# A change to a kernel

A Trainium2 kernel in raw Bass. Each change is traced through the code before it is run; then its result is given, and at the end why.

## The inputs

The reference program's inputs, by name, type and shape:

~~~text
x: int32 [8, 1024]
L0_tok_embed_table: float32 [256, 128]
L0_tok_conv_w: float32 [128, 8, 2]
L0_tok_proj_w: float32 [64, 128]
L0_tok_proj_b: float32 [64]
L0_attn_W_ih_0: float32 [256, 64]
L0_attn_W_hh_0: float32 [256, 256]
L0_attn_b_ih_0: float32 [256]
L0_attn_b_hh_0: float32 [256]
L0_attn_W_ih_1: float32 [256, 256]
L0_attn_W_hh_1: float32 [256, 256]
L0_attn_b_ih_1: float32 [256]
L0_attn_b_hh_1: float32 [256]
L0_attn_fc_w: float32 [64, 256]
L0_attn_fc_b: float32 [64]
L0_ffn_attention_mask: float32 [8, 1, 1, 1024]
L0_ffn_wr: float32 [64, 1]
L0_ffn_br: float32 [1]
L0_ffn_w1: float32 [64, 256]
L0_ffn_b1: float32 [256]
L0_ffn_w2: float32 [256, 64]
L0_ffn_b2: float32 [64]
L1_attn_Wk1: float32 [64, 64]
L1_attn_bk1: float32 [64]
L1_attn_Wk2: float32 [64, 64]
L1_attn_bk2: float32 [64]
L1_attn_Wq1: float32 [64, 64]
L1_attn_bq1: float32 [64]
L1_attn_Wq2: float32 [64, 64]
L1_attn_bq2: float32 [64]
L1_attn_Wv: float32 [64, 64]
L1_attn_bv: float32 [64]
L1_attn_ln_w: float32 [64]
L1_attn_ln_b: float32 [64]
L1_attn_Wo: float32 [64, 64]
L1_attn_bo: float32 [64]
L1_ffn_Wg: float32 [64, 8]
L1_ffn_bg: float32 [8]
L1_ffn_bias: float32 [8]
L1_ffn_W1: float32 [8, 64, 128]
L1_ffn_b1: float32 [8, 128]
L1_ffn_W2: float32 [8, 128, 64]
L1_ffn_b2: float32 [8, 64]
~~~

## The kernel

This version passes the check below. Parts that the changes do not touch are left out, as marked.

~~~python
from contextlib import ExitStack
import numpy as np
import concourse.bass as bass
from concourse import mybir
ALU = mybir.AluOpType
ACT = mybir.ActivationFunctionType
F32 = mybir.dt.float32
F16 = mybir.dt.float16
BF16 = mybir.dt.bfloat16
I32 = mybir.dt.int32
AX = mybir.AxisListType
P = 128
KEEP = 511
B, T = 8, 1024
# ... lines 15 to 18 left out
NT = B * TT
# ... lines 20 to 22 left out
RINGS = (128, 256)
LATE = U + 1
OFF = 2 * U + 2
EPS = 1e-5
MAGIC = 1.5 * 2.0 ** 23
W_FF1, W_KQ1, W_V, W_G, W_E1, W_WR, W_END = W_AT = 0, 256, 384, 448, 456, 1480, 1481
S_L0, S_L1, S_FC, S_TAB, S_PROJ, S_FF1, S_KQ1, S_V, S_G, S_E1, S_WR, S_END = range(12)
OPEN = 1
UNIT = 128
SUBS = 4 * (T // UNIT - 1)
PERIOD, LEAD = 32, 33
ROWS = 65
class Room:
    def __init__(self, sb, name, n):
        self.n = n
        self.cur, self.xc, self.sq, self.nrm = (sb(f"{name}_{i}", [P, n, D]) for i in ("cur", "xc", "sq", "nrm"))
        self.xs = sb(f"{name}_xs", [P, n, 2, D], F16)
        self.stat = sb(f"{name}_stat", [P, 5, n])
    def each(self, i):
# ... lines 42 to 50 stand in the diff
    def __call__(self, ins):
        ins.then_inc(self.sem, 1)
        self.n += 1
        at = self.base + self.n
        self.eng.wait_ge(self.sem, at if self.i is None else self.i * self.per + at)
    def loop(self, i, per):
        self.base, self.n, self.i, self.per = self.base + self.n, 0, i, per
    def end(self, count):
        assert self.n == self.per, (self.n, self.per)
        self.base, self.n, self.i = self.base + self.per * count, 0, None
def build(nc, a, out, kept):
    with ExitStack() as ctx:
        def sb(name, shape, dt=F32):
            return ctx.enter_context(nc.sbuf_tensor(name, shape, dt))
        def sem(name):
            return ctx.enter_context(nc.semaphore(name))
        banks = [ctx.enter_context(nc.psum_tensor(f"bank{2 * i}{2 * i + 1}", [P, 1024], F32)) for i in range(4)]
        bank = [banks[i // 2][:, i % 2 * 512:i % 2 * 512 + 512] for i in range(8)]
        P_CONV, P_PROJ, P_TURN = bank[6][:, 0:2 * P], bank[6][:, 2 * P:3 * P], bank[6].bitcast(F16)[:, 6 * P:8 * P]
        M_TURN, M_ALL = bank[7][:, 0:P], bank[7][:, P:P + 8]
        O_SUM, O_TURN, O_WR = bank[7][:, 0:P], bank[7].bitcast(F16)[:, 2 * P:4 * P], bank[7][:, 2 * P:2 * P + NT]
# ... lines 72 to 79 left out
        eye16 = sb("eye16", [P, P], F16)
        wx = [sb(f"wx{i}", [P, W_END], F16) for i in range(2)]
# ... lines 82 to 93 left out
        scl = sb("scl", [P, S_END])
        inv = sb("inv", [P, S_END])
        stat = sb("stat", [P, 8, 8])
# ... lines 97 to 106 left out
        s_mxt, s_mxd, s_mxa = (sem(f"largest_weights_{n}") for n in ("turned", "diagonal", "spread"))
        s_tab = sem("table_summed")
        s_tabw = sem("blank_cleared")
        s_tabr = sem("table_split")
        s_prep = sem("weights_ready")
        s_bias = sem("biases_split")
        s_prep1 = sem("later_weights_ready")
        s_relo = sem("relu_low")
        s_wide = sem("wide_constants")
        s_pinit = sem("pool_constants")
        s_oh = sem("onehot_ready")
        s_conv = sem("conv_summed")
        s_relu = sem("conv_relu")
        s_proj = sem("proj_summed")
        prep, done = Signals(sem, "prepared"), Signals(sem, "output")
        s_nrm = sem("normalised")
        s_xc, s_sq, s_var, s_rstd, s_xh, s_xs, s_tr, s_xt = (
            sem(n) for n in ("centred", "squared", "variance", "rstd", "norm_high", "norm_split", "norm_turned", "norm_copied"))
        s_part = [sem("part0_ready"), sem("part1_ready")]
        s_sum = [sem("sum0_ready"), sem("sum1_ready")]
        s_hi = [sem("state0_high"), sem("state1_high")]
# ... lines 128 to 133 stand in the diff
            sem(n) for n in ("ff_hidden", "ff_gelu", "ff_summed", "ff_copied", "ff_turned", "ff_kept", "router_summed"))
        s_wr, s_wt, s_wtc, s_wall, s_kept, s_enough, s_digit = (
            sem(n) for n in ("router_ready", "router_turned", "router_copied", "router_spread", "router_kept",
                             "enough_above", "digit_counted"))
        s_thr, s_thr_all, s_above, s_rank8 = (
            sem(n) for n in ("threshold", "threshold_spread", "above_ready", "places_counted"))
        s_kq, s_kqg, s_ph, s_th, s_thr_r, s_v, s_vr = (
            sem(n) for n in ("kq_hidden", "kq_gelu", "kq_phase", "kq_tanh", "phase_kept", "values_summed", "values_kept"))
        s_abs, s_phk, s_phi, s_s, s_sm, s_k, s_kt, s_st, s_mem, s_att, s_rt = (
            sem(n) for n in ("phases_absolute", "key_phasors", "phasors", "scores", "scores_masked", "keys_turned",
                             "keys_copied", "memory_added", "memory_summed", "attention_summed", "attention_kept"))
        s_half, s_half_kept = sem("last_half_turned"), sem("last_half_kept")
        s_row_b, s_row_k, s_bvc = sem("norm_row_spread"), sem("norm_row_kept"), sem("value_bias_centred")
        s_lnb = sem("norm_bias_spread")
        s_wo, s_sd, s_rs, s_wor, s_wadd = (sem(n) for n in ("att_projected", "att_variance", "att_rstd", "att_scaled",
                                                            "att_row_added"))
        s_gt, s_lg, s_rank, s_lm, s_ex, s_wgt, s_wgt_t, s_wgt_c, s_wgt_out, s_wgt_rows = (
            sem(n) for n in ("gates_summed", "gates_biased", "gates_compared", "gates_shifted", "gates_exp",
                             "weights_ready_for_turn", "weights_turned", "weights_copied", "weights_in_dram",
# ... lines 153 to 182 left out
        big = lo_space[:, 0:W_END]
# ... lines 184 to 196 left out
        bproj = tmp("bproj", [P, D])
# ... lines 198 to 200 left out
        relu0 = [tmp(f"relu0_{i}", [P, 2, 4, P], F16) for i in ("hi", "lo")]
        relu = [tmp(f"relu_{i}", [P, 2, P], F16) for i in ("hi", "lo")]
        wproj16 = [tmp(f"wproj_{i}", [P, D], F16) for i in ("hi", "lo")]
        inv_proj = tmp("inv_proj", [P, 1])
        most = tmp("most", [P, 9])
# ... lines 206 to 208 left out
        prep_room, done_room = Room(tmp, "prepare", 2), Room(tmp, "output", 2)
        h_f = [tmp(f"h{l}_f", [P, 2, KH, B]) for l in range(2)]
        loads = [
# ... lines 212 to 215 left out
            [(bproj[:, :], a["proj_b"].partition_broadcast(P)),
             (fcb[:, :], a["fc_b"].partition_broadcast(P)), (eye16[:, :], a["eye16"])],
            [(brec[0:ROWS, :, :].rearrange("p a h -> p (a h)"), a["brec"].partition_broadcast(ROWS)),
             (bsum[0:ROWS, B_O:B_O + 2 * D], a["bov"].partition_broadcast(ROWS))],
            [(big[:, :], a["wx"]), (gate_bias[:, :], a["gb"].partition_broadcast(P)),
# ... lines 221 to 233 left out
        def norm_high(act, n, k):
            act.wait_ge(s_nrm, n + 1)
            act.wait_ge(s_tr, OPEN + k)
            act.activation(xs[:, :, 0, :], nrm[:, :, :], ACT.Copy).then_inc(s_xh, 1)
        def norm_low(dve, k):
            dve.wait_ge(s_xh, k + 1)
            dve.tensor_tensor(xs[:, :, 1, :], nrm[:, :, :], xs[:, :, 0, :], ALU.subtract).then_inc(s_xs, 1)
        def norm_turn(pe, dst, k):
            pe.wait_ge(s_xs, OPEN + k + 1)
            pe.wait_ge(s_xt, OPEN + k)
            for t in range(TT):
                mm = pe.transpose(dst.bitcast(F16)[:, t * P:(t + 1) * P],
                                  xs[:, t, :, :].rearrange("p a d -> p (a d)"), eye16[:, :])
            mm.then_inc(s_tr, 1)
        def norm_copy(act, dst, src, k):
            act.wait_ge(s_tr, OPEN + k + 1)
            act.activation(dst, src.bitcast(F16)[:, 0:T], ACT.Copy).then_inc(s_xt, 1)
        def mean_of(dve, link, r, total):
            link(dve.reduce_sum(total, r.cur[:, :, :], AX.X))
        def centre(dve, r, g, total):
            dve.scalar_tensor_tensor(r.xc[:, :, :], total.unsqueeze(2).to_broadcast([P, r.n, D]), -1.0 / D,
                                     r.cur[:, :, :], ALU.mult, ALU.add).then_inc(g.centred, 1)
        def square(act, r, g, k):
            act.wait_ge(g.centred, k + 1)
            act.activation(r.sq[:, :, :], r.xc[:, :, :], ACT.Square, scale=D ** -0.5).then_inc(g.squared, 1)
        def variance(dve, r, g, k):
            dve.wait_ge(g.squared, k + 1)
            dve.reduce_sum(r.stat[:, 2, :], r.sq[:, :, :], AX.X).then_inc(g.variance, 1)
        def root(pool, link, r, g, k):
            pool.wait_ge(g.variance, k + 1)
            link(pool.tensor_scalar(r.stat[:, 3, :], r.stat[:, 2, :], EPS, None, ALU.add))
            pool.tensor_tensor(r.stat[:, 4, :], r.stat[:, 3, :], nhalf[:, 0:r.n], ALU.pow).then_inc(g.rstd, 1)
        def scale(dve, r, g, k):
            dve.wait_ge(g.rstd, k + 1)
            dve.tensor_tensor(r.nrm[:, :, :], r.xc[:, :, :], r.each(4), ALU.mult).then_inc(g.normal, 1)
        def high_of(act, r, g, k, turned):
            act.wait_ge(g.normal, k + 1)
            if turned:
                act.wait_ge(g.turned, turned)
            act.activation(r.xs[:, :, 0, :], r.nrm[:, :, :], ACT.Copy).then_inc(g.high, 1)
        def low_of(dve, r, g, k):
            dve.wait_ge(g.high, k + 1)
            dve.tensor_tensor(r.xs[:, :, 1, :], r.nrm[:, :, :], r.xs[:, :, 0, :], ALU.subtract).then_inc(g.split, 1)
        def turn(pe, r, g, k, dst):
            pe.wait_ge(g.split, k + 1)
            for t in range(r.n):
                mm = pe.transpose(dst[:, t * P:(t + 1) * P], r.xs[:, t, :, :].rearrange("p a d -> p (a d)"),
                                  eye16[:, :])
            mm.then_inc(g.turned, 1)
        def turned_to(act, g, k, dst, src, n):
            act.wait_ge(g.turned, k + 1)
            act.activation(dst, src.rearrange("p (b t) -> p b t", b=n), ACT.Copy).then_inc(g.copied, 1)
        def rows_of(x, n):
            return x.unsqueeze(1).to_broadcast([P, n, D])
        by_tile = res[:, :, 0:D].rearrange("p (b t) d -> p b t d", t=TT)
        total = res[:, :, D].rearrange("p (b t) -> p b t", t=TT)
        xt_by = xt[:, :].rearrange("p (b t) -> p b t", b=B)
        pair = lambda x: x.rearrange("p (b d) -> p b d", d=D)
        def place(m):
            return m // 4, 2 * (m % 4)
        def one_hot(dve, m, c):
            if not 0 <= m < SUBS:
                return
            b, v = c // 2, c % 2
            if c == 0:
                dve.wait_ge(s_ids[m % 4], 16 * (m // 4 + 1))
                if m >= 2:
                    dve.wait_ge(s_conv, m + 1)
            ins = dve.tensor_scalar(onehot[:, m % 2, v, b, :], ids[:, m % 4, b, :], vid[:, v:v + 1], None,
# ... lines 303 to 322 stand in the diff
                for c in (2 * (o - 24), 2 * (o - 24) + 1):
# ... lines 324 to 331 stand in the diff
                             skip_group_check=True)
        def prepare_scalar(act, m, o):
            if not 0 <= m < SUBS:
                return
            j, b0 = place(m + 4)
            if o == 22:
                act.wait_ge(s_conv, m + 3)
                act.activation(relu[0][:, :, :].rearrange("p b t -> p (b t)"), P_CONV, ACT.Relu).then_inc(s_relu, 1)
            elif o == 30:
# ... lines 341 to 347 stand in the diff
                return
            j, b0 = place(m + 4)
            r = prep_room
            if o == 23:
                dve.wait_ge(s_relu, m + 3)
                rectified_low(dve, relu[1][:, :, :].rearrange("p b t -> p (b t)"), P_CONV,
# ... lines 354 to 364 stand in the diff
            elif o == 31:
                variance(dve, r, prep, m + 2)
            elif o == 33:
                scale(dve, r, prep, m + 2)
            elif o == 35:
                low_of(dve, r, prep, m + 2)
        def rectified_low(dve, low, conv, high):
            dve.scalar_tensor_tensor(low, conv, 0.0, high, ALU.max, ALU.subtract).then_inc(s_relo, 1)
        def output_tensor(pe, m, o):
# ... lines 374 to 380 stand in the diff
                for c in range(turns.index(o), turns.index(o) + turns.count(o)):
# ... lines 382 to 395 stand in the diff
            w, part = ((wfc_hi, 0), (wfc_lo, 0), (wfc_hi, 1))[n // 2]
            return pe.matmul(own[:, q * D:(q + 1) * D], h[1][:, n % 2, at:at + UNIT, part, b], w[:, n % 2, :],
                             start=(n == 0), stop=(n == 5), skip_group_check=True)
        def route(pe, j, b):
            at = b * TT + j
            for part in range(2):
                mm = pe.matmul(O_WR[:, at:at + 1], xt[:, at * P:(at + 1) * P], wx[part][:, W_WR:W_WR + 1],
                               start=(part == 0), stop=(part == 1), skip_group_check=True)
            return mm
        def output_scalar(act, m, o):
# ... lines 406 to 416 stand in the diff
                return
# ... lines 418 to 439 stand in the diff
            pe.transpose(M_TURN[0:n, :], src, eye[:, :]).then_inc(s_mxt, 1)
        def exponents(dve, link, n, k):
            most_of, held, exponent = (stat[0:n, 7, i:i + 1] for i in range(3))
            dve.wait_ge(s_mxt, k)
            link(dve.tensor_reduce(most_of, M_TURN[0:n, :], AX.X, ALU.max))
            link(dve.tensor_scalar(held, most_of, 2.0 ** -100, None, ALU.max))
            link(dve.tensor_scalar(exponent.bitcast(I32), held.bitcast(I32), 0x7F800000, None, ALU.bitwise_and))
            dve.tensor_scalar(mdiag[0:n, 0:n], eye[0:n, 0:n], exponent, None, ALU.mult).then_inc(s_mxd, 1)
        def most_spread(pe, n, k):
            pe.wait_ge(s_mxd, k)
            pe.matmul(M_ALL[:, 0:n], ones32[0:n, :], mdiag[0:n, 0:n], start=True, stop=True).then_inc(s_mxa, 1)
        def scales(dve, link, a, z, k):
            n = z - a
            dve.wait_ge(s_mxa, k)
            link(dve.reciprocal(stat[:, 1, 0:n], M_ALL[:, 0:n]))
            link(dve.tensor_scalar(scl[:, a:z], stat[:, 1, 0:n], 2.0 ** 13, None, ALU.mult))
            dve.tensor_scalar(inv[:, a:z], M_ALL[:, 0:n], 2.0 ** -13, None, ALU.mult).then_inc(s_prep, 1)
        wide_at = (0, 256, 384, 448, 456, 712, 968, 1224, 1480, 1481)
        def wide_most(dve, link, c):
            if c == 0:
                dve.wait_ge(s_w[6], 16 * len(loads[6]))
            if c == 2:
                own = big[:, W_V:W_V + D]
# ... lines 463 to 481 stand in the diff
                    ins.then_inc(s_big, 1)
        def second_layer(dve, link, i):
# ... lines 484 to 491 stand in the diff
        def behind(g):
            return (g + LEAD) // PERIOD, (g + LEAD) % PERIOD
        def add(pe, own, w, h, steps):
            for m in range(KH):
                for k in range(KH):
                    mm = pe.matmul(own[:, m, :], w[:, k, m * P:(m + 1) * P], steps(h, k),
                                   start=False, stop=False, skip_group_check=True)
            return mm
        def rec_tensor(pe, g):
            def low(layer, s):
                if 0 <= s < T:
                    pe.wait_ge(s_lo[layer], OPEN + s)
                    at = (s - 1) % RINGS[layer]
                    add(pe, sums(layer, s // U)[:, :, s % U, :], whh_hi[layer], h[layer],
                        lambda h, k: h[:, k, at, 1, :]).then_inc(s_sum[layer], 1)
                elif s == T and layer == 0:
                    pe.wait_ge(s_lo[layer], OPEN + T)
            def high(layer, s):
                if 0 <= s < T:
                    pe.wait_ge(s_hi[layer], OPEN + s)
                    at = (s - 1) % RINGS[layer]
                    add(pe, sums(layer, s // U)[:, :, s % U, :], whh_hi[layer], h[layer],
# ... lines 514 to 517 left out
                if 0 <= n < T // U:
                    for i in count:
                        piece(pe, n, i)
            u, n = g % U, g // U
            low(0, g - LATE)
            low(1, g - OFF - LATE)
            high(0, g)
            high(1, g - OFF)
            if u == 0:
                if 1 <= n <= T // U:
                    rest_of_high(pe, 0, n - 1)
                filled(n - 2, range(4, 7), before1)
            elif u == 1:
                filled(n - 2, range(7, 14), before1)
            elif u == 2:
                filled(n + 1, range(0, 3), before0)
                if 3 <= n <= T // U + 2:
                    rest_of_high(pe, 1, n - 3)
            else:
                filled(n + 1, range(3, 6), before0)
                filled(n - 1, range(0, 4), before1)
            k, o = behind(g)
            prepare_tensor(pe, k, o)
            prepare_tensor(pe, k - 1, o + PERIOD)
            output_tensor(pe, k - 5, o + PERIOD)
            output_tensor(pe, k - 6, o + 2 * PERIOD)
            if k == 2 and o == 13:
                most_turn(pe, most[:, 0:S_END - S_FF1], S_END - S_FF1, 3)
            elif k == 2 and o == 22:
                most_spread(pe, S_END - S_FF1, 3)
        def rest_of_high(pe, layer, n):
            own = sums(layer, n)
            first = (n * U - 1) % RINGS[layer]
            if first == RINGS[layer] - 1:
                spans = ((0, 1, first), (1, U, 0))
            else:
                spans = ((0, U, first),)
            for a, z, at in spans:
                add(pe, own[:, :, a:z, :], whh_lo[layer], h[layer],
                    lambda h, k: h[:, k, at:at + z - a, 0, :])
        def before0(pe, n, i):
            m, part = i // 3, i % 3
            own = sums(0, n)[:, m, :, :]
            if part == 0:
                pe.matmul(own, bias[:, m * P:(m + 1) * P], ones[:, 0:U * B], start=(m == 0), stop=False,
                          skip_group_check=True)
            else:
                if i == 1 and n * U % UNIT == 0:
                    pe.wait_ge(prep.copied, 2 + 4 * (n * U // UNIT))
# ... lines 567 to 583 left out
        def rec_scalar(act, g, scale):
# ... lines 585 to 602 left out
            prepare_scalar(act, k - 1, o + PERIOD)
            output_scalar(act, k - 5, o + PERIOD)
            output_scalar(act, k - 6, o + 2 * PERIOD)
        def rec_vector(dve, link, g):
# ... lines 607 to 614 left out
            prepare_vector(dve, link, k - 1, o + PERIOD)
            output_vector(dve, link, k - 5, o + PERIOD)
            output_vector(dve, link, k - 6, o + 2 * PERIOD)
# ... lines 618 to 627 left out
            elif k == 3 and o < 20 and o % 10 != 5:
                wide_weights(dve, link, o - (o > 5) - (o > 15))
        def wide_tables(pool, link, c):
            if c == 0:
                pool.wait_ge(s_w[6], 16 * len(loads[6]))
            if c == 0:
                link(pool.tensor_tensor(gate_bias[:, 0:NE], gate_bias[:, 0:NE], gate_bias[:, NE:2 * NE], ALU.add))
            elif c == 1:
                link(pool.tensor_copy(groupb[:, :], group[:, :]))
            elif c == 2:
                link(pool.tensor_copy(trixb[:, :], trix[:, :]))
        def rec_pool(pool, link, g):
            k, o = behind(g)
            if k == 1 and 10 <= o < 13:
                wide_tables(pool, link, o - 10)
            if k == 2 and o == 24:
                pool.wait_ge(s_prep, 4)
                own = bias[0:ROWS, B_V:B_V + D]
# ... lines 646 to 652 stand in the diff
                begin(r, i)
                mean_of(dve, link, r, totals[i])
                centre(dve, r, g, totals[i])
            for i, r in enumerate(halves_of):
                variance(dve, r, g, k + i)
            between()
            for i, r in enumerate(halves_of):
                scale(dve, r, g, k + i)
                after(r, i)
                low_of(dve, r, g, k + i)
        def halves_scalar(act, g, k, dst, banks, turned, between):
            for i, r in enumerate(halves_of):
                square(act, r, g, k + i)
            between()
            for i, r in enumerate(halves_of):
                high_of(act, r, g, k + i, turned)
            for i in range(2):
                turned_to(act, g, k + i, dst[:, 4 * i:4 * i + 4, :], banks[i].bitcast(F16)[:, 0:4 * P], 4)
# ... lines 671 to 687 left out
        xs = tmp("xs", [P, TT, 2, D], F16)
# ... lines 689 to 730 left out
        def _(sp):
            def some_ids(sp, m):
                j, b0 = place(m + 4)
                sp.dma_start(ids[:, m % 4, :, :],
                             a["x"][b0:b0 + 2, j * UNIT - 1:(j + 1) * UNIT].partition_broadcast(P)).then_inc(
                                 s_ids[m % 4], 16)
            for g in range(7):
                for dst, src in loads[g]:
                    sp.dma_start(dst, src).then_inc(s_w[g], 16)
# ... lines 740 to 742 left out
            for m in range(4, SUBS):
# ... lines 744 to 771 left out
        def _(pool):
# ... lines 773 to 780 left out
            pool.memset(stat[:, 5, 7:8], 0.0).then_inc(s_pinit, 1)
# ... lines 782 to 790 left out
            def scale_rows(l):
                own = bias[0:ROWS, l * H:(l + 1) * H]
                pool.tensor_tensor(own, own, scl[0:ROWS, l:l + 1].to_broadcast([ROWS, H]), ALU.mult).then_inc(s_bias, 1)
            pool.wait_ge(s_w[5], 16 * len(loads[5]))
            for l in range(2):
                link(pool.tensor_tensor(bsum[0:ROWS, l * H:(l + 1) * H], brec[0:ROWS, 2 * l, :],
                                        brec[0:ROWS, 2 * l + 1, :], ALU.add))
# ... lines 798 to 802 left out
            for i, r in enumerate(halves_of):
                root(pool, link, r, prep, i)
# ... lines 805 to 808 left out
            for i, r in enumerate(halves_of):
                root(pool, link, r, done, SUBS + i)
            pool.wait_ge(done.copied, SUBS + 2)
            pool.memset(nrmw[:, :, D:D + 1], 0.0).then_inc(s_fcb, 1)
            def second_rstd(b):
                pool.wait_ge(s_var, b + 1)
                link(pool.tensor_scalar(stat[:, 3, :], stat[:, 2, :], EPS, None, ALU.add))
                pool.tensor_tensor(stat[:, 4, :], stat[:, 3, :], nhalf[:, :], ALU.pow).then_inc(s_rstd, 1)
            for b in range(B):
                second_rstd(b)
            def read_rstd(b):
                pool.wait_ge(s_sd, b + 1)
                pool.tensor_tensor(stat[:, 7, :], stat[:, 6, :], nhalf[:, :], ALU.pow).then_inc(s_rs, 1)
            def third_rstd(x):
                pool.wait_ge(s_var, B + x + 1)
                link(pool.tensor_scalar(stat[:, 3, :], stat[:, 2, :], EPS, None, ALU.add))
                pool.tensor_tensor(stat[:, 4, :], stat[:, 3, :], nhalf[:, :], ALU.pow).then_inc(s_rstd, 1)
# ... lines 826 to 842 left out
        def _(act):
# ... lines 844 to 850 left out
            def load_scale(i):
                r = act.alloc_register(f"rescale{i}")
                act.reg_load(r, inv[0:1, i:i + 1].bitcast(I32))
# ... lines 854 to 862 left out
            halves_scalar(act, prep, 0, xr[:, :, 0:UNIT], (bank[4], bank[5]), 0,
# ... lines 864 to 892 left out
            def last_copy():
                for half, (turned, kept) in enumerate(((s_half, s_half_kept), (s_tr, s_xt))):
                    act.wait_ge(turned, 1 if half == 0 else OPEN + B)
# ... lines 896 to 913 left out
            halves_scalar(act, done, SUBS, xt_by[:, :, T - UNIT:T], (bank[5], bank[6]), SUBS, lambda: ff_gelu(0, 0))
# ... lines 915 to 1054 left out
            for n in range(slots):
                b, e = divmod(n, NE)
                y, step = divmod(n + 3, NE)
# ... lines 1058 to 1073 left out
        def _(pe):
# ... lines 1075 to 1087 left out
            most_turn(pe, stat[:, 5, 3:5], 2, 1)
# ... lines 1089 to 1100 left out
            most_turn(pe, stat[:, 5, 0:3], 3, 2)
# ... lines 1102 to 1110 left out
            for i, r in enumerate(halves_of):
                turn(pe, r, prep, i, bank[4 + i].bitcast(F16))
# ... lines 1113 to 1115 left out
            pe.wait_ge(prep.copied, 2)
# ... lines 1117 to 1124 left out
            def on_norm(dst, w0, width, b, half):
                for part in range(2):
                    mm = pe.matmul(dst, wx[part][:, w0:w0 + width], xt[:, bass.ds(b * T + half * 512, 512)],
                                   start=(part == 0), stop=(part == 1), skip_group_check=True)
                return mm
            def on_norm_tokens(bnk, w0, width, b, row=None):
                if row is not None:
                    row_bias(bnk, row)
                for t in range(TT):
                    for part in range(2):
                        mm = pe.matmul(bnk[:, t * width:(t + 1) * width], xt[:, bass.ds(b * T + t * P, P)],
                                       wx[part][:, w0:w0 + width], start=(row is None and part == 0),
# ... lines 1137 to 1210 left out
            for i, r in enumerate(halves_of):
                turn(pe, r, done, SUBS + i, bank[5 + i].bitcast(F16))
            for i in range(2):
                pe.wait_ge(done.copied, SUBS + i + 1)
                for q in range(4):
                    mm = route(pe, T // UNIT - 1, 4 * i + q)
# ... lines 1217 to 1227 left out
            begun, begun_second, summed, prepared, turned = range(5)
            digits = {(0, summed): 0, (1, begun_second): 1, (1, turned): 2, (2, summed): 3, (3, begun): 4,
                      (3, prepared): 5, (4, begun_second): 6, (4, turned): 7}
# ... lines 1231 to 1233 left out
            for b in range(B):
                if 0 < b < B - 1:
                    ff_hidden(b + 1, 0)
                digit_at(b, begun)
# ... lines 1238 to 1244 left out
                digit_at(b, summed)
# ... lines 1246 to 1251 left out
                digit_at(b, turned)
            def last_turn():
                pe.wait_ge(s_xs, OPEN + B)
                pe.wait_ge(s_xt, OPEN + B - 1)
                for half, signal in enumerate((s_half, s_tr)):
                    for t in range(4):
                        mm = pe.transpose(bank[5 + half].bitcast(F16)[:, t * P:(t + 1) * P],
                                          xs[:, half * 4 + t, :, :].rearrange("p a d -> p (a d)"), eye16[:, :])
# ... lines 1260 to 1339 left out
            def gates(x, dst):
# ... lines 1341 to 1343 left out
                on_norm_tokens(dst, W_G, NE, x).then_inc(s_gt, 1)
            def weights_turned(x, dst):
                pe.wait_ge(s_wgt, x + 1)
                pe.transpose(dst, gleft[:, :, :].rearrange("p e t -> p (e t)"), eye[:, :]).then_inc(s_wgt_t, 1)
            def hidden(n):
                b, e = divmod(n, NE)
# ... lines 1350 to 1361 left out
            def second(n):
                b, e = divmod(n, NE)
# ... lines 1364 to 1415 left out
            for n in range(slots):
                b, e = divmod(n, NE)
                y, step = divmod(n + 3, NE)
# ... lines 1419 to 1433 left out
        def _(dve):
# ... lines 1435 to 1444 left out
            link(dve.tensor_reduce(stat[:, 5, 4:5], wproj[:, :], AX.X, ALU.max, apply_absolute_value=True))
# ... lines 1446 to 1450 left out
            dve.tensor_reduce(stat[:, 5, 3:4], bank[0][:, :], AX.X, ALU.max,
                              apply_absolute_value=True).then_inc(s_mx, 1)
# ... lines 1453 to 1457 left out
            hi, lo = (t[:, :, :, :].rearrange("p a b c -> p (a b c)") for t in tab)
            link(dve.tensor_scalar(hi, tables, scl[:, S_TAB:S_TAB + 1], None, ALU.mult))
            dve.scalar_tensor_tensor(lo, tables, scl[:, S_TAB:S_TAB + 1], hi, ALU.mult, ALU.subtract).then_inc(s_tabr, 1)
            link(dve.tensor_scalar(wproj16[0][:, :], wproj[:, :], scl[:, S_PROJ:S_PROJ + 1], None, ALU.mult))
            link(dve.scalar_tensor_tensor(wproj16[1][:, :], wproj[:, :], scl[:, S_PROJ:S_PROJ + 1], wproj16[0][:, :],
                                          ALU.mult, ALU.subtract))
            link(dve.tensor_tensor(inv_proj[:, :], inv[:, S_TAB:S_TAB + 1], inv[:, S_PROJ:S_PROJ + 1], ALU.mult))
            dve.wait_ge(s_w[3], 16 * len(loads[3]))
            link(dve.tensor_reduce(stat[:, 0, 4:5], wih0[:, :], AX.X, ALU.max, apply_absolute_value=True))
            for i in range(3):
                link(dve.tensor_reduce(stat[:, 0, i + 5:i + 6], wrec[:, i, :, :], AX.XY, ALU.max,
                                       apply_absolute_value=True))
            link(dve.tensor_reduce(stat[:, 5, 2:3], wfc[:, :, :], AX.XY, ALU.max, apply_absolute_value=True))
            link(dve.tensor_tensor(stat[:, 5, 0:1], stat[:, 0, 4:5], stat[:, 0, 5:6], ALU.max))
            dve.tensor_tensor(stat[:, 5, 1:2], stat[:, 0, 6:7], stat[:, 0, 7:8], ALU.max).then_inc(s_mx, 1)
# ... lines 1473 to 1478 left out
            link(dve.reduce_sum(stat[0:ROWS, 7, 4:5], own, AX.X))
            dve.scalar_tensor_tensor(own, stat[0:ROWS, 7, 4:5].to_broadcast([ROWS, D]), -1.0 / D, own, ALU.mult,
                                     ALU.add).then_inc(s_bvc, 1)
# ... lines 1482 to 1487 left out
            def split(hi, lo, w, s):
                link(dve.tensor_scalar(hi, w, scl[:, s:s + 1], None, ALU.mult))
                return dve.scalar_tensor_tensor(lo, w, scl[:, s:s + 1], hi, ALU.mult, ALU.subtract)
            link(split(whh_hi[0][:, :, :], whh_lo[0][:, :, :], wrec[:, 0, :, :], S_L0))
            dve.wait_ge(s_w[4], 16 * len(loads[4]))
            def begin(r, i):
                dve.wait_ge(s_proj, i + 1)
                link(dve.scalar_tensor_tensor(r.cur[:, :, :], pair(bank[2 + i][:, 0:4 * D]), inv_proj[:, :],
                                              rows_of(bproj[:, :], 4), ALU.mult, ALU.add))
            def between():
                split(wih0_hi[:, :], wih0_lo[:, :], wih0[:, :], S_L0).then_inc(s_prep, 1)
                lead_in(dve, lambda e, g: rec_vector(e, link, g), -12, -9)
            halves_vector(dve, link, prep, 0, begin, lambda r, i: None, between, [r.stat[:, 0, :] for r in halves_of])
            for i, r in enumerate(halves_of):
                dve.tensor_tensor(by_tile[:, 4 * i:4 * i + 4, 0, :], r.cur[:, :, :], rows_of(fcb[:, :], 4), ALU.add)
# ... lines 1503 to 1506 left out
            def begin(r, i):
                dve.wait_ge(s_fc, SUBS + i + 1)
                link(dve.scalar_tensor_tensor(r.cur[:, :, :], pair(bank[4 + i][:, 0:4 * D]), inv[:, S_FC:S_FC + 1],
                                              by_tile[:, 4 * i:4 * i + 4, tile, :], ALU.mult, ALU.add))
            def after(r, i):
                dve.wait_ge(done.normal, SUBS + i + 1)
                dve.tensor_tensor(by_tile[:, 4 * i:4 * i + 4, tile, :], r.xc[:, :, :], r.nrm[:, :, :], ALU.add)
            halves_vector(dve, link, done, SUBS, begin, after, lambda: None,
                          [total[:, 4 * i:4 * i + 4, tile] for i in range(2)])
            dve.wait_ge(s_rw, SUBS + 2)
            dve.tensor_scalar(wr[:, :], O_WR, inv[:, S_WR:S_WR + 1], column(WR_B), ALU.mult, ALU.add).then_inc(s_wr, 1)
            dve.wait_ge(s_wr, 1)
            def to_float(src, dst):
                link(dve.tensor_scalar(flip, src, 31, -1, ALU.arith_shift_right, ALU.bitwise_xor))
                link(dve.scalar_tensor_tensor(dst, flip, -2 ** 31, src, ALU.bitwise_or, ALU.bitwise_xor))
            for r in range(8):
# ... lines 1523 to 1528 left out
                link(dve.tensor_scalar(junk, wall if r else banks[3][:, :], cand.bitcast(F32), 0.0, ALU.is_ge, ALU.add, accum_out=cnt))
# ... lines 1530 to 1549 left out
            link(dve.tensor_tensor(weigh[:, :], equal_w, above_w, ALU.add))
            def second_in(b):
# ... lines 1552 to 1554 left out
                dve.tensor_tensor(xc2[:, b % 2, :, :], tmp8[:, :, :], res[:, span(b), :], ALU.add).then_inc(s_xc, 1)
            def second_variance(b):
                dve.wait_ge(s_sq, b + 1)
                dve.reduce_sum(stat[:, 2, :], sq[:, :, :], AX.X).then_inc(s_var, 1)
            def second_out(b):
                dve.wait_ge(s_rstd, b + 1)
                dve.tensor_tensor(nrm[:, :, :], xc2[:, b % 2, :, 0:D], spread(stat[:, 4, :]), ALU.mult).then_inc(s_nrm, 1)
                dve.wait_ge(s_nrm, b + 1)
                dve.tensor_tensor(res[:, span(b), :], xc2[:, b % 2, :, :], nrmw[:, :, :], ALU.add)
                norm_low(dve, b)
            def rounded(b):
                own = rph[:, b * T:(b + 1) * T]
                dve.wait_ge(s_th, 2 * b + 2)
                link(dve.tensor_scalar(whole[:, :], own, column(GRID), column(GRID), ALU.add, ALU.subtract))
# ... lines 1569 to 1592 left out
            def memory(b):
# ... lines 1594 to 1597 left out
                for t in range(2, TT):
                    ins = dve.tensor_tensor(mem[:, t, :], mem[:, t - 1, :], bank[4][:, (t - 1) * D:t * D], ALU.add)
# ... lines 1600 to 1602 left out
            def variance_of(b):
                dve.wait_ge(s_wo, b + 1)
                dve.scalar_tensor_tensor(stat[:, 6, :], bank[6][:, 0:TT], 1.0 / D, posr[:, :], ALU.mult,
                                         ALU.add).then_inc(s_sd, 1)
            def add_out(b):
                own, part = res[:, span(b), 0:D], tmp8[:, :, 0:D]
                link(dve.tensor_tensor(own, own, rows(cwb[:, :]), ALU.add))
                dve.wait_ge(s_rs, b + 1)
                dve.tensor_tensor(part, tokens(bank[7][:, :]), spread(stat[:, 7, :]), ALU.mult).then_inc(s_wor, 1)
                dve.wait_ge(s_wor, b + 1)
                link(dve.tensor_tensor(own, own, part, ALU.add))
            dve.tensor_scalar(lnb[:, :], ones32[:, :], column(LN_B), None, ALU.mult).then_inc(s_lnb, 1)
            per = lambda x: x.unsqueeze(2).to_broadcast([P, TT, NE])
            def third_mean(x):
                link(dve.reduce_sum(stat[:, 0, :], res[:, span(x), 0:D], AX.X))
            def third_centre(x):
                dve.wait_ge(s_nrm, B + x)
                dve.scalar_tensor_tensor(xc[:, :, :], spread(stat[:, 0, :]), -1.0 / D, res[:, span(x), 0:D], ALU.mult,
                                         ALU.add).then_inc(s_xc, 1)
            def mean_back(x):
                own = res[:, span(x), :]
                link(dve.scalar_tensor_tensor(own[:, :, 0:D], spread(own[:, :, D]), 1.0 / D, own[:, :, 0:D], ALU.mult,
                                              ALU.add))
            def third_variance(x):
                dve.wait_ge(s_sq, B + x + 1)
                dve.reduce_sum(stat[:, 2, :], sq[:, :, :], AX.X).then_inc(s_var, 1)
            def third_scale(x):
                dve.wait_ge(s_rstd, B + x + 1)
                dve.wait_ge(s_xs, OPEN + B + x)
                dve.tensor_tensor(nrm[:, :, :], xc[:, :, :], spread(stat[:, 4, :]), ALU.mult).then_inc(s_nrm, 1)
            def third_low(x):
                norm_low(dve, B + x)
            def gate_logits(x, src):
# ... lines 1636 to 1638 left out
                dve.scalar_tensor_tensor(lg[:, :, :], src.rearrange("p (t e) -> p t e", t=TT), inv[:, S_G:S_G + 1],
                                         gate_bias[:, 0:NE].unsqueeze(1).to_broadcast([P, TT, NE]), ALU.mult,
                                         ALU.add).then_inc(s_lg, 1)
                dve.wait_ge(s_lg, x + 1)
                link(dve.tensor_reduce(gst[:, 0, :], lg[:, :, :], AX.X, ALU.max))
# ... lines 1644 to 1648 left out
            def gate_rank(x):
                link(dve.reduce_sum(grank[:, :, :], gdiff[:, :, :, :], AX.X))
                link(dve.tensor_scalar(gsel[:, :, :], grank[:, :, :], 1.5, None, ALU.is_lt))
            def gate_weights(x):
                dve.wait_ge(s_ex, x + 1)
                link(dve.tensor_tensor(gc[:, :, :], gex[:, :, :], gsel[:, :, :], ALU.mult))
                link(dve.reduce_sum(gst[:, 1, :], gc[:, :, :], AX.X))
# ... lines 1656 to 1704 left out
            def mult(n):
                b, e = divmod(n, NE)
# ... lines 1707 to 1713 left out
            def add_experts(b):
                dve.wait_ge(s_moet, b + 1)
                own = res[:, span(b), 0:D].rearrange("p (h i) d -> p h i d", h=2)
                dve.tensor_tensor(own, halves(bank[7]), own, ALU.add).then_inc(s_fin, 1)
            for n in range(slots):
                b, e = divmod(n, NE)
                y, step = divmod(n + 3, NE)
# ... lines 1721 to 1750 left out
def lay_out(inp):
# ... lines 1752 to 1759 left out
    wx = np.concatenate([
# ... lines 1761 to 1785 left out
        own = slice(half * D, half * D + D)
# ... lines 1787 to 1789 left out
    a = {
        "x": f("x"),
        "wx": twice(wx), "wih0": twice(f("L0_attn_W_ih_0").T),
# ... lines 1793 to 1810 left out
        "eye16": np.eye(P, dtype=np.float16),
# ... lines 1812 to 1826 left out
~~~

## The check

Each version is built for the chip and then run in the instruction-level simulator with its race detector on. The run must end, and the outputs must be finite and agree with the reference within bounds. A version can fail by a data race, a semaphore race, a deadlock, NaN or inf, wrong values, a read of memory that it has not written, or a refusal by the build. The simulator fills memory that was never written with NaN and refuses most reads of bytes that still belong to an earlier tile.

## Change 1, to the kernel above

~~~diff
--- before.py
+++ after.py
@@ -42,9 +42,9 @@
         return self.stat[:, i, :].unsqueeze(2).to_broadcast([P, self.n, D])
 class Signals:
     def __init__(self, sem, name):
-        (self.centred, self.squared, self.variance, self.rstd, self.normal, self.high, self.split, self.turned,
-         self.copied) = (sem(f"{name}_{n}") for n in (
-             "centred", "squared", "variance", "rstd", "normal", "high", "split", "turned", "copied"))
+        (self.begun, self.summed, self.centred, self.squared, self.variance, self.rstd, self.normal, self.high,
+         self.split, self.turned, self.copied) = (sem(f"{name}_{n}") for n in (
+             "begun", "summed", "centred", "squared", "variance", "rstd", "normal", "high", "split", "turned", "copied"))
 class Chain:
     def __init__(self, eng, sem):
         self.eng, self.sem, self.base, self.n, self.i, self.per = eng, sem, 0, 0, None, 0
@@ -128,6 +128,8 @@
         s_h = [sem("state0_ready"), sem("state1_ready")]
         s_lo = [sem("state0_low"), sem("state1_low")]
         s_big = sem("wide_weights_split")
+        s_widest, s_wide_high = sem("wide_groups_searched"), sem("wide_groups_high")
+        s_late_high = sem("later_weights_high")
         s_fc = sem("fc_summed")
         s_fcb = sem("pool_tail")
         s_ff, s_g, s_y, s_yc, s_yt, s_ytr, s_rw = (
@@ -303,20 +305,21 @@
                                     ALU.is_equal)
             if c == 3:
                 ins.then_inc(s_oh, 1)
+        CONV, OUT_SUMS = (0, 1, 2, 3, 6, 7, 8, 9, 10, 13, 16, 17, 18, 19, 20, 21), (54, 54, 55, 55, 59, 59, 60, 60, 61, 61, 62, 63)
+        def turn_one(pe, r, t, dst):
+            return pe.transpose(dst[:, t * P:(t + 1) * P], r.xs[:, t, :, :].rearrange("p a d -> p (a d)"), eye16[:, :])
         def prepare_tensor(pe, m, o):
             if not 0 <= m < SUBS:
                 return
-            if 4 <= o < 12 or 14 <= o < 22:
-                b, n = (o - 4) // 10, (o - 4) % 10
+            if o in CONV:
+                b, n = divmod(CONV.index(o), 8)
                 v, tap, part = n // 4, n // 2 % 2, n % 2
-                if o == 4:
+                if b == 0 and n == 0:
                     pe.wait_ge(s_oh, m + 2)
-                elif o == 14 and m:
-                    pe.wait_ge(prep.copied, m + 2)
                 mm = pe.matmul(P_CONV[:, b * P:(b + 1) * P], tab[part][:, v, tap, :],
                                onehot[:, m % 2, v, b, tap:tap + P], start=(n == 0), stop=(n == 7),
                                skip_group_check=True)
-                if o == 21:
+                if b == 1 and n == 7:
                     mm.then_inc(s_conv, 1)
             elif 24 <= o < 27:
                 pe.wait_ge(s_relo, m + 3)
@@ -324,8 +327,13 @@
                     mm = project(pe, P_PROJ, [x[:, c // 3, :] for x in relu], c // 3, c % 3)
                 if o == 26:
                     mm.then_inc(s_proj, 1)
-            elif o == 44:
-                turn(pe, prep_room, prep, m + 2, P_TURN)
+            elif o == 36:
+                pe.wait_ge(prep.split, m + 3)
+                if m:
+                    pe.wait_ge(prep.copied, m + 2)
+                turn_one(pe, prep_room, 0, P_TURN)
+            elif o == 37:
+                turn_one(pe, prep_room, 1, P_TURN).then_inc(prep.turned, 1)
         def project(pe, own, x, b, c):
             part, w = ((0, 0), (0, 1), (1, 0))[c]
             return pe.matmul(own[:, b * D:(b + 1) * D], x[part], wproj16[w][:, :], start=(c == 0), stop=(c == 2),
@@ -341,7 +349,7 @@
                 square(act, prep_room, prep, m + 2)
             elif o == 34:
                 high_of(act, prep_room, prep, m + 2, m + 2)
-            elif o == 45:
+            elif o == 38:
                 turned_to(act, prep, m + 2, xr[:, b0:b0 + 2, j * UNIT:(j + 1) * UNIT], P_TURN, 2)
         def prepare_vector(dve, link, m, o):
             if not 0 <= m < SUBS:
@@ -354,11 +362,13 @@
                               relu[0][:, :, :].rearrange("p b t -> p (b t)"))
             elif o == 27:
                 dve.wait_ge(s_proj, m + 3)
-                link(dve.scalar_tensor_tensor(r.cur[:, :, :], pair(P_PROJ), inv_proj[:, :], rows_of(bproj[:, :], 2),
-                                              ALU.mult, ALU.add))
+                dve.scalar_tensor_tensor(r.cur[:, :, :], pair(P_PROJ), inv_proj[:, :], rows_of(bproj[:, :], 2),
+                                         ALU.mult, ALU.add).then_inc(prep.begun, 1)
             elif o == 28:
-                mean_of(dve, link, r, r.stat[:, 0, :])
+                dve.wait_ge(prep.begun, m + 1)
+                dve.reduce_sum(r.stat[:, 0, :], r.cur[:, :, :], AX.X).then_inc(prep.summed, 1)
             elif o == 29:
+                dve.wait_ge(prep.summed, m + 1)
                 centre(dve, r, prep, r.stat[:, 0, :])
             elif o == 30:
                 dve.tensor_tensor(by_tile[:, b0:b0 + 2, j, :], r.cur[:, :, :], rows_of(fcb[:, :], 2), ALU.add)
@@ -374,7 +384,7 @@
             if not 0 <= m < SUBS:
                 return
             j, b0 = place(m)
-            turns = (54, 55, 59, 60, 60, 61, 62, 63, 64, 65, 66, 67)
+            turns = OUT_SUMS
             if o in turns:
                 if o == turns[0]:
                     pe.wait_ge(s_lo[1], OPEN + (j + 1) * UNIT)
@@ -382,14 +392,17 @@
                     mm = output(pe, O_SUM, c // 6, j, b0 + c // 6, c % 6)
                 if o == turns[-1]:
                     mm.then_inc(s_fc, 1)
-            elif o == 77:
-                turn(pe, done_room, done, m, O_TURN)
-            elif o in (79, 80):
-                if o == 79:
+            elif o == 75:
+                pe.wait_ge(done.split, m + 1)
+                turn_one(pe, done_room, 0, O_TURN)
+            elif o == 76:
+                turn_one(pe, done_room, 1, O_TURN).then_inc(done.turned, 1)
+            elif o in (78, 79):
+                if o == 78:
                     pe.wait_ge(done.copied, m + 1)
                     pe.wait_ge(s_big, 1)
-                mm = route(pe, j, b0 + o - 79)
-                if o == 80:
+                mm = route(pe, j, b0 + o - 78)
+                if o == 79:
                     mm.then_inc(s_rw, 1)
         def output(pe, own, q, j, b, n):
             at = j * UNIT % RINGS[1]
@@ -406,11 +419,11 @@
             if not 0 <= m < SUBS:
                 return
             j, b0 = place(m)
-            if o == 71:
+            if o == 69:
                 square(act, done_room, done, m)
-            elif o == 75:
+            elif o == 73:
                 high_of(act, done_room, done, m, m)
-            elif o == 78:
+            elif o == 77:
                 turned_to(act, done, m, xt_by[:, b0:b0 + 2, j * UNIT:(j + 1) * UNIT], O_TURN, 2)
         def output_vector(dve, link, m, o):
             if not 0 <= m < SUBS:
@@ -418,22 +431,24 @@
             j, b0 = place(m)
             r = done_room
             own = by_tile[:, b0:b0 + 2, j, :]
-            if o == 68:
+            if o == 64:
                 dve.wait_ge(s_fc, m + 1)
-                link(dve.scalar_tensor_tensor(r.cur[:, :, :], pair(O_SUM), inv[:, S_FC:S_FC + 1], own, ALU.mult,
-                                              ALU.add))
-            elif o == 69:
-                mean_of(dve, link, r, total[:, b0:b0 + 2, j])
+                dve.scalar_tensor_tensor(r.cur[:, :, :], pair(O_SUM), inv[:, S_FC:S_FC + 1], own, ALU.mult,
+                                         ALU.add).then_inc(done.begun, 1)
+            elif o == 66:
+                dve.wait_ge(done.begun, m + 1)
+                dve.reduce_sum(total[:, b0:b0 + 2, j], r.cur[:, :, :], AX.X).then_inc(done.summed, 1)
+            elif o == 68:
+                dve.wait_ge(done.summed, m + 1)
+                centre(dve, r, done, total[:, b0:b0 + 2, j])
             elif o == 70:
-                centre(dve, r, done, total[:, b0:b0 + 2, j])
+                variance(dve, r, done, m)
             elif o == 72:
-                variance(dve, r, done, m)
-            elif o == 74:
                 scale(dve, r, done, m)
-            elif o == 75:
+            elif o == 73:
                 dve.wait_ge(done.normal, m + 1)
                 dve.tensor_tensor(own, r.xc[:, :, :], r.nrm[:, :, :], ALU.add)
-            elif o == 76:
+            elif o == 74:
                 low_of(dve, r, done, m)
         def most_turn(pe, src, n, k):
             pe.wait_ge(s_mx, k)
@@ -463,19 +478,22 @@
                 link(dve.reduce_sum(stat[:, 5, 0:1], own, AX.X))
                 link(dve.scalar_tensor_tensor(own, stat[:, 5, 0:1].to_broadcast([P, D]), -1.0 / D, own, ALU.mult, ALU.add))
             if c < 9:
-                link(dve.tensor_reduce(most[:, c:c + 1], big[:, wide_at[c]:wide_at[c + 1]], AX.X, ALU.max,
-                                       apply_absolute_value=True))
+                dve.tensor_reduce(most[:, c:c + 1], big[:, wide_at[c]:wide_at[c + 1]], AX.X, ALU.max,
+                                  apply_absolute_value=True).then_inc(s_widest, 1)
             elif c == 9:
-                link(dve.tensor_reduce(most[:, 4:5], most[:, 4:8], AX.X, ALU.max))
+                dve.wait_ge(s_widest, 9)
+                dve.tensor_reduce(most[:, 4:5], most[:, 4:8], AX.X, ALU.max).then_inc(s_widest, 1)
             elif c == 10:
+                dve.wait_ge(s_widest, 10)
                 dve.tensor_copy(most[:, 5:6], most[:, 8:9]).then_inc(s_mx, 1)
         def wide_weights(dve, link, c):
             at = wide_at
             i, of = c % 9, (S_FF1, S_KQ1, S_V, S_G, S_E1, S_E1, S_E1, S_E1, S_WR)[c % 9]
             a, z = at[i], at[i + 1]
             if c < 9:
-                link(dve.tensor_scalar(wx[0][:, a:z], big[:, a:z], scl[:, of:of + 1], None, ALU.mult))
+                dve.tensor_scalar(wx[0][:, a:z], big[:, a:z], scl[:, of:of + 1], None, ALU.mult).then_inc(s_wide_high, 1)
             else:
+                dve.wait_ge(s_wide_high, i + 1)
                 ins = dve.scalar_tensor_tensor(wx[1][:, a:z], big[:, a:z], scl[:, of:of + 1], wx[0][:, a:z],
                                                ALU.mult, ALU.subtract)
                 if c == 17:
@@ -484,8 +502,9 @@
             hi, lo, w, of = ((wih1_hi, wih1_lo, wrec[:, 1, :, :], S_L1), (whh_hi[1], whh_lo[1], wrec[:, 2, :, :], S_L1),
                              (wfc_hi, wfc_lo, wfc[:, :, :], S_FC))[i // 2]
             if i % 2 == 0:
-                link(dve.tensor_scalar(hi[:, :, :], w, scl[:, of:of + 1], None, ALU.mult))
+                dve.tensor_scalar(hi[:, :, :], w, scl[:, of:of + 1], None, ALU.mult).then_inc(s_late_high, 1)
             else:
+                dve.wait_ge(s_late_high, i // 2 + 1)
                 ins = dve.scalar_tensor_tensor(lo[:, :, :], w, scl[:, of:of + 1], hi[:, :, :], ALU.mult, ALU.subtract)
                 if i == 5:
                     ins.then_inc(s_prep1, 1)
@@ -646,7 +665,7 @@
                 pool.tensor_tensor(own, own, scl[0:ROWS, S_V:S_V + 1].to_broadcast([ROWS, D]), ALU.mult).then_inc(s_wide, 1)
             if o == 31 and 0 <= k < SUBS:
                 root(pool, link, prep_room, prep, k + 2)
-            if o == 72 - 2 * PERIOD and 0 <= k - 6 < SUBS:
+            if o == 70 - 2 * PERIOD and 0 <= k - 6 < SUBS:
                 root(pool, link, done_room, done, k - 6)
         def halves_vector(dve, link, g, k, begin, after, between, totals):
             for i, r in enumerate(halves_of):
~~~

### Trace

**Step 1, the hunks in order.**
- `Signals`: new semaphores `begun` and `summed` for each instance (`prep`, `done`).
- New semaphores `s_widest`, `s_wide_high`, `s_late_high`.
- `prepare_tensor`: conv matmuls into `P_CONV` (bank 6) move from offsets 4..11 and 14..21 to `CONV`. The wait `prep.copied >= m + 2` leaves the conv and goes in front of the transposes, now at 36 and 37 (were at 44).
- `prepare_scalar`: the copy out of `P_TURN` (bank 6) moves from 45 to 38.
- `prepare_vector`: `link` is replaced by `prep.begun` and `prep.summed` at 27, 28, 29.
- `output_tensor`: 12 sums at `OUT_SUMS`, transposes at 75 and 76, routes at 78 and 79 (bank 7).
- `output_scalar`: 69, 73, 77. `output_vector`: 64, 66, 68, 70, 72, 73, 74, with `done.begun` and `done.summed`.
- `wide_most`, `wide_weights`, `second_layer`: links replaced by counted semaphores.
- `rec_pool`: output root at 70 instead of 72.

**Step 2, counts of the new signals.** `halves_vector` does not touch `begun` or `summed`, so both start at 0. Block m=0 increments `prep.begun` to 1 at 27 and waits for 1 at 28. `summed` works the same way at 28 and 29. The last block, m=27 (SUBS = 4*7 = 28), waits for 28 after 28 increments. `done` has the same counts. Only the vector engine increments them, once per block, and each is waited before the next, so no other increment can meet a wait.

**Step 3, wide weights.** Do all readers of `most` follow their writers? `c` = 0..8 increments `s_widest` to 9. `c == 9` has `wait_ge(s_widest, 9)` and raises it to 10. `c == 10` waits for 10, copies column 8 to 5, and signals `s_mx`. Every column is covered. In `wide_weights`, `c` = 9..17 waits for `i + 1`, that is 1..9, and part `i` was the (i+1)-th increment. In `second_layer`, i = 1, 3, 5 waits for 1, 2, 3. These close. The mean subtraction on `big` at `c == 2` keeps its links.

**Step 4, output sums.** `OUT_SUMS` has 2+2+2+2+2+1+1 = 12 entries. The loop over `turns.index(o)` and `turns.count(o)` gives c = 0,1 at 54, and so on to c = 11 at 63. `n` = c % 6 starts a group at c = 0 and c = 6, one after the other and in disjoint columns. `s_fc` rises at 63, and the vector engine waits `s_fc >= m + 1` at 64. No count is lost.

**Step 5, output chain.** Centre 68, square 69, variance and root 70, scale 72, high 73, low 74, transposes 75 and 76, copy 77, routes 78 and 79. Does any wait point at a later step of its own producer? Each consumer waits at the same or a later offset, so no cycle appears. `turn_one` at 75 follows `done.split >= m + 1`, and both transposes sit on the same queue before the `turned` increment.

**Step 6, bank 7.** `O_TURN` is fp32 columns 128..255, next to `O_SUM` and `O_WR`. After the transposes at 76, the next tensor write is a route at 78, behind `pe.wait_ge(done.copied, m + 1)`. Block m+1 starts its sums at 54, equal to 86 of block m, later still on the same queue. The vector read of `O_SUM` at 64 precedes the transposes through `done.split`. A previous block's route at 79 equals 47 of this one, before 54. Bank 7 stays exclusive.

**Step 7, bank 6, data order.** `P_CONV` is columns 0..255, `P_PROJ` 256..383, `P_TURN` fp32 columns 384..511. The conv for m starts at 0, equal to 32 of m-1. The project of m-1 at 24 already waited for `s_relo`, which follows both reads of `P_CONV`. The turn at 36 waits for `prep.copied >= m + 2`, the previous copy, so the bytes of `P_TURN` are not overwritten early.

**Step 8, bank 6, engine against engine.** `PERIOD` = 32, and both `prepare_tensor(pe, k, o)` and `prepare_tensor(pe, k - 1, o + PERIOD)` run in one step.
- Old: transposes of m-1 at 44 are offset 12 of m, the copy at 45 is offset 13, and no conv sits at 12 or 13. At offset 14 the conv waited for `prep.copied >= m + 2`, exactly the copy of m-1.
- New: transposes of m-1 at 36 and 37 are offsets 4 and 5 of m. The copy at 38 is offset 6. `CONV` holds 6, 7, 8, 9, 10, so conv matmuls start again at 6, with no wait for the copy.

First trip: k = 1, o = 6, g = 5. Tensor issues conv m=1, n=4, into bank 6, all partitions. Scalar waits for `prep.turned >= 3`, satisfied by the transpose at g = 4, and reads bank 6.

**Step 9, can the recurrence order them?** In step g the tensor queue does `low` and `high`, whose waits name states from earlier steps, then the conv. The scalar queue's `prepare_scalar(act, k - 1, ...)` follows hidden lines 585 to 602. For the conv at offset 6 to be ordered after the copy, a wait between the transpose at 5 and this conv would have to be met only after the copy. The printed ones are `s_lo` and `s_hi`, which concern states, not the copy. In the other direction, the copy waits only for `turned`, raised before this conv. Even if hidden scalar waits put the copy after the `high` sums of its step, the conv comes behind them. The remaining conv at 7..10 has no `copied` wait either; the next is at 36.

**Step 10, does sharing a bank matter with disjoint columns?** The Trainium skill's PSUM page says a TensorE write with a ScalarE read on the same bank and quadrant collides even at disjoint columns, and must be guarded by bank. The check names a bank conflict as a data race. The removed wait was the line doing this.

**Step 11, remaining place.** `s_oh >= m + 2` is now waited at offset 0 instead of 4. The `one_hot` calls and the lead-in bounds of the tensor queue are left out, so a hang there cannot be decided.

**Step 12, weighing.** The counted signals and bank 7 close. Bank 6 does not: the scalar copy of `P_TURN` and the conv matmul at offset 6 are unordered, first at g = 5. The hidden `one_hot` position is a lesser risk of a hang. The expected result is a data race by bank conflict.

Verdict before the run: it fails with a data race (chance of passing: 22 in 100).

### Result

The version failed with a data race.

~~~text
PsumBankConflict: PSUM bank conflict (core 0): DVE READ(bank67) and the earlier PE WRITE(bank67) both use PSUM bank 6, partitions 0-31, and nothing orders them: the earlier instruction is PE instruction #92 and engine DVE is only synchronized with PE instructions through #80.
Prior Instruction I-10238 :  PE Matmult out=[dt.float32@bank67_set:[[1024, 128], [1, 128]]] in=[dt.float16@onehot_set+516:[[1032, 128], [1, 128]], dt.float16@tab1_set:[[512, 128], [1, 128]]] start_tensor_calc=False stop_tensor_calc=False tile_size=(128, 128) tile_position=(0, 0) 
Current Instruction I-41449 : DVE TensorScalarPtr wait:S[proj_summed]>=3 out=[dt.float32@prepare_cur_set:[[128, 128], [1, 128]]] in=[dt.float32@bank67_set+256:[[1024, 128], [1, 128]], dt.float32@inv_proj_set:[[1, 128], [1, 1]], dt.float32@bproj_set:[[64, 128], [0, 2], [1, 64]]] op0=AluOpType.mult reverse0=False op1=AluOpType.add reverse1=False apply_transpose=False is_tensor_scalar_addr=False is_scalar_tensor_tensor=True is_tensor_tensor_scan=False negate_second_output=False  update:S[prepared_begun]++1
~~~

## Trying a fix

DVE's prepare read at offset 27 (proj_summed>=3, so m=0) takes P_PROJ at bank67+256, at g=-6. PE #92 reads onehot+516 and tab1: conv m=1, n=1, at CONV offset 1, g=0. DVE is ordered only through #80, likely the project at 26; #92 has overtaken its read. The new CONV offsets 0 and 1 fall at g=-1 and 0, where high waits at most for the opening state; the printed link to scalar's square starts at g=1. The conv start therefore needs prep.begun >= m, signalled by that read itself. Step 8's conflict is a second fault: at offset 6 nothing holds the conv behind the P_TURN copy. It needs prep.copied >= m + 2 there. Both waits keep the new schedule.

~~~diff
--- before.py
+++ after.py
@@ -317,4 +317,8 @@
                 if b == 0 and n == 0:
                     pe.wait_ge(s_oh, m + 2)
+                    if m:
+                        pe.wait_ge(prep.begun, m)
+                elif b == 0 and n == 4 and m:
+                    pe.wait_ge(prep.copied, m + 2)
                 mm = pe.matmul(P_CONV[:, b * P:(b + 1) * P], tab[part][:, v, tap, :],
                                onehot[:, m % 2, v, b, tap:tap + P], start=(n == 0), stop=(n == 7),
~~~

prep.begun reaches m with block m-1's read of P_PROJ, and its next increment follows DVE's wait at 28. prep.copied reaches m + 2 with block m-1's copy. That copy needs the transposes at offsets 4 and 5, and the sums of its step stand before the conv in the tensor queue, so no cycle appears in the printed code. The remaining risks are hidden scalar or lead-in waits that close a cycle, and another conflict or race from the moved stages that this early stop hid. Chance of passing: 80 in 100.

The patched version gave wrong values.

~~~text
output 0 (8, 1024, 64): relative error 4.486e-01 (under 2e-2 is asked for); farthest at (6, 570, 61): -1.9812074899673462 for 12.515619277954102
~~~

### A second try, on top of the first

The run shows both orderings closed: it ends, and a value fault that they hid now shows. The message gives output 0 off by 4.486e-01, farthest at batch 6, token 570. Batch 6 is the b=0 half of its pair. In CONV that half's group takes offsets 0 to 3 and 6 to 9, while turn_one of the previous block runs at 4 and 5 in the same bank 6. The Trainium skill's PSUM page says that a transpose of 2-byte elements clears the bank's written-bits, so n=4 overwrites the sum of n=0 to 3. The b=1 group, from 10 on, stays whole. Bank 7's groups are not split so. The transposes must fall between the two groups: conv at 0 to 7, turns at 40 and 41, copy at 42, and the copied wait at the second group's start.

~~~diff
--- before.py
+++ after.py
@@ -306,5 +306,5 @@
             if c == 3:
                 ins.then_inc(s_oh, 1)
-        CONV, OUT_SUMS = (0, 1, 2, 3, 6, 7, 8, 9, 10, 13, 16, 17, 18, 19, 20, 21), (54, 54, 55, 55, 59, 59, 60, 60, 61, 61, 62, 63)
+        CONV, OUT_SUMS = (0, 1, 2, 3, 4, 5, 6, 7, 10, 13, 16, 17, 18, 19, 20, 21), (54, 54, 55, 55, 59, 59, 60, 60, 61, 61, 62, 63)
         def turn_one(pe, r, t, dst):
             return pe.transpose(dst[:, t * P:(t + 1) * P], r.xs[:, t, :, :].rearrange("p a d -> p (a d)"), eye16[:, :])
@@ -319,5 +319,5 @@
                     if m:
                         pe.wait_ge(prep.begun, m)
-                elif b == 0 and n == 4 and m:
+                elif b == 1 and n == 0 and m:
                     pe.wait_ge(prep.copied, m + 2)
                 mm = pe.matmul(P_CONV[:, b * P:(b + 1) * P], tab[part][:, v, tap, :],
@@ -332,10 +332,10 @@
                 if o == 26:
                     mm.then_inc(s_proj, 1)
-            elif o == 36:
+            elif o == 40:
                 pe.wait_ge(prep.split, m + 3)
                 if m:
                     pe.wait_ge(prep.copied, m + 2)
                 turn_one(pe, prep_room, 0, P_TURN)
-            elif o == 37:
+            elif o == 41:
                 turn_one(pe, prep_room, 1, P_TURN).then_inc(prep.turned, 1)
         def project(pe, own, x, b, c):
@@ -354,5 +354,5 @@
             elif o == 34:
                 high_of(act, prep_room, prep, m + 2, m + 2)
-            elif o == 38:
+            elif o == 42:
                 turned_to(act, prep, m + 2, xr[:, b0:b0 + 2, j * UNIT:(j + 1) * UNIT], P_TURN, 2)
         def prepare_vector(dve, link, m, o):
~~~

The first group now ends at 7, the transposes at offsets 8 and 9 clear bits that nobody needs, and the second group starts at 10 behind the copy, as the kernel's old wait had it. The sixteen offsets stay distinct, and the copy at 42 is still earlier than the old 45, so before0 gets its count in time. The remaining risk is another value fault in the moved output stages or a hidden line that relies on an offset. Chance of passing: 90 in 100.

The patched version passed the check.

The patched version passed in the simulator, not on a chip, and the patch cures the reported conflict, that of step 8 and the cleared written-bits. No run reported or tested alone the pair of step 8. The transposes go back from 36 and 37 to 40 and 41, part of the change's gain in offsets. "the printed link to scalar's square starts at g=1" is false: the producers of `s_hi` are left out, so the first try guessed that link.

## Why change 1 failed

Two engines on one bank and quadrant need ordering, even at disjoint columns (the Trainium skill's PSUM page and the message). By that page a chip is harmed whenever the two overlap in time. Before the change block 1's conv began at offset 4, g = 3, behind `s_hi[0]` waits up to `OPEN + 3`. These likely ordered it behind the vector read of `P_PROJ`; the producer lines are left out. `prep.begun` is raised by the read itself.

The fault behind the wrong values has its own rule, from the same page: a transpose of 2-byte elements clears the bank's written-bits whatever its flags, and a later matmul without a start overwrites where the bit is clear. So no such transpose may fall inside an open accumulation group of its bank and quadrants. Before the change the groups stood at 4 to 11 and 14 to 21, and the transposes at 44, offset 12 of the next block, between the two. No wait can cure this, since one queue issues both; the order of issue can, or another bank for the transposes.

The trace in hindsight. The forecast was right, but by another pair than the reported one: scalar copy of `P_TURN` against conv at offset 6. Step 10 decided it, with the bank rule that also governs the real pair.

Step 7 checked readers of `P_CONV` and the `P_TURN` bytes, but not the vector read of `P_PROJ` at 27. Step 12's "first at g = 5" holds only for its own pair: bank 6 is already unordered against conv n = 1 at g = 0. Step 10 also says that the check names a bank conflict as a data race. The printed check lists only a data race; that a bank conflict counts as one is seen from the result.

Step 8 placed the transposes at offsets 4 and 5 and conv again from 6, but looked only for a conflict between engines. It did not ask what the transposes do to the open group's written-bits, which the run of the first try showed as wrong values.

Step 11 rested on left-out lines; the first result shows that block 1's `s_oh` wait was met, and the patched version ended.

To carry over. When matmuls into a shared PSUM bank move, list every other engine's read or write of that bank in the same quadrants, at any column, and find the wait that orders each. Check the lead-in steps too, where recurrence waits are absent or already met. Then list the tensor queue's own instructions in issue order, and keep transposes of 1- or 2-byte elements and other starts out of every open group of that bank in the same quadrants.
